# A change to a kernel

A Trainium2 kernel in Tile for eight cores. Each change is traced through the code before it is run; then its result is given, and at the end why.

## The inputs

From the reference program:

~~~python
kernel_name = 'mk_adaln_d1_jaxref_r4_824275'
~~~

The reference program's inputs, by name, type and shape, before any split over the cores:

~~~text
L0_attn_x: bfloat16 [8, 512, 256]
L0_attn_W_attn: bfloat16 [256, 768]
L0_attn_b_attn: bfloat16 [768]
L0_attn_W_proj: bfloat16 [256, 256]
L0_attn_b_proj: bfloat16 [256]
L0_attn_bias_table: bfloat16 [32, 16]
L0_ffn_Wg: bfloat16 [8, 256]
L0_ffn_W1: bfloat16 [8, 512, 256]
L0_ffn_b1: bfloat16 [8, 512]
L0_ffn_A1: bfloat16 [8, 16, 256]
L0_ffn_B1: bfloat16 [8, 512, 16]
L0_ffn_W2: bfloat16 [8, 256, 512]
L0_ffn_b2: bfloat16 [8, 256]
L0_ffn_A2: bfloat16 [8, 16, 512]
L0_ffn_B2: bfloat16 [8, 256, 16]
L0_ffn_W3: bfloat16 [8, 512, 256]
L0_ffn_b3: bfloat16 [8, 512]
L0_ffn_A3: bfloat16 [8, 16, 256]
L0_ffn_B3: bfloat16 [8, 512, 16]
L0_c: bfloat16 [8, 256]
L0_wmod: bfloat16 [256, 1536]
~~~

## The kernel

This version passes the check below. Parts that the changes do not touch are left out, as marked.

~~~python
import math
import numpy as np
import concourse.bass as bass
from concourse import mybir
from concourse.kernels.custom_comms.operand import DstId, remote_transfer
from concourse.libnrt import PhysicalAddress, get_dma_mask_from_physical, logical_to_physical_core_id
_AX = ("core_a", "core_b", "hbm")
F32 = mybir.dt.float32
FR = mybir.dt.float32r
BF = mybir.dt.bfloat16
U32 = mybir.dt.uint32
I32 = mybir.dt.int32
F16 = mybir.dt.float16
AF = mybir.ActivationFunctionType
ALU = mybir.AluOpType
T = 512
NE = 8
GROUPS = [list(range(8))]
def input_shard_spec():
    s = {"L0_attn_x": (_AX, None, None), "L0_c": (_AX, None)}
    for n in ("W1", "A1", "B1", "W2", "A2", "B2", "W3", "A3", "B3"):
        s["L0_ffn_" + n] = (_AX, None, None)
    return s
def _bucket_diff():
    d = np.arange(384) - 127
    rp = np.maximum(d, 0)
    big = 16 + (np.log(np.maximum(rp, 1).astype(np.float32) / 16) / math.log(8) * 16).astype(np.int32)
    b = np.where(rp < 16, rp, np.minimum(big, 31))
    m = np.zeros((32, 384), np.float32)
    m[b, np.arange(384)] = 1.0
    m[31] -= 1.0
    return m
def kernel(tc, ins, outs):
    nc = tc.nc
    V, S, G, PE, SP = nc.vector, nc.scalar, nc.gpsimd, nc.tensor, nc.sync
    I = {k.replace("L0_", ""): v for k, v in ins.items()}
# ... lines 37 to 40 left out
    for p in range(128):
        cst_np[p, 128 + (p // 16) % 2] = 0.25
        cst_np[p, 132 + p // 32] = 1.0 if p % 32 == 16 else 0.0
    cst_np[:, 136:144] = np.arange(8)
    for p in range(128):
# ... lines 46 to 51 left out
    vec_d = nc.dram_tensor("vecbias", [16, 384], F32)
    raw_d = nc.dram_tensor("rawbias", [16, 384], F32)
    ET = mybir.EngineType
# ... lines 55 to 57 left out
    ):
        ps_pool = tc.psum_pool(name="ps", bufs=1)
        PS = ps_pool.__enter__()
        def ps_s():
            return PS.tile([128, 2, 512], F32, name="s", tag="s", bufs=3)
        def ps_sb():
            return PS.tile([128, 2048], BF, name="sb", tag="s", bufs=3)
        def ps_y():
            return PS.tile([128, 512], F32, name="y", tag="y", bufs=2)
        def ps_yb():
            return PS.tile([128, 1024], BF, name="yb", tag="y", bufs=2)
        ps_m = ps_y
        cache = {}
        def ct(shape, dt, name):
            if name not in cache:
                cache[name] = C.tile(shape, dt, name=name)
            return cache[name]
        att_pool = tc.sbuf_pool(name="att", bufs=1)
        A = att_pool.__enter__()
        def at(shape, dt, name):
            return A.tile(shape, dt, name=name)
# ... lines 79 to 94 left out
        w1 = A.tile([128, 4, 256], BF, name="w1", tag="w1")
# ... lines 96 to 105 left out
        w3 = A.tile([128, 4, 256], BF, name="w3", tag="w3")
# ... lines 107 to 114 left out
        def vcols(i0, ni, c0, nc_):
            return bass.AP(tensor=vbase.tensor, offset=vbase.offset + 2048 * i0 + c0,
                           ap=[list(vbase.ap[0]), [1024, 2 * ni], [288, 4], [128, 2], [1, nc_]])
# ... lines 118 to 135 left out
        def layernorm_stats(src, name, adds=True):
            st = ct([128, 4, 6], F32, name + "st")
            mv = ct([128, 4, 2], F32, name + "mv")
            rs = ct([128, 4], F32, name + "rs")
            for tb in range(4):
                V.bn_stats(out=st[:, tb, :], in_=src[:, tb, :])
            for tb in range(4):
                V.bn_aggr(out=mv[:, tb, :], in_=st[:, tb, :])
            V.tensor_scalar(rs[:], mv[:, :, 1], 1e-5, None, ALU.add)
            S.activation(rs[:], rs[:], AF.Ln)
            S.activation(rs[:], rs[:], AF.Exp, scale=-0.5)
            return mv, rs
        def warm(n, wps=None):
            if wps is None:
                wps = ps_s()[:, 0, :]
            for _ in range(n):
                PE.matmul(wps.rearrange("p (a b) -> p a b", a=4), wz[:], wz[:].unsqueeze(1).broadcast_to((128, 4, 128)),
                          start=True, stop=True)
# ... lines 154 to 178 left out
        rok = ct([128, 4, 16], F32, "rok")
        okc = ct([128, 2], F32, "okc")
        bad = ct([128, 2], BF, "bad")
        V.memset(bad[:], 0.0)
        V.tensor_scalar(rok[0:32, 0, :], tbl[:], -10.0, None, ALU.is_ge)
        V.scalar_tensor_tensor(rok[0:32, 1, :], tbl[:], 10.0, rok[0:32, 0, :], ALU.is_le, ALU.mult, accum_out=okc[0:32, 1:2])
        V.tensor_scalar(bad[0:32, 1:2], okc[0:32, 1:2], 15.5, 512.0, ALU.is_lt, ALU.mult)
        S.dma_start(out=vec_d[:, :], in_=bex[:])
        E = at([128, 16, 256], F32, "E")
# ... lines 188 to 197 left out
        xn = A.tile([128, 4, 256], FR, name="xn", tag="xn")
# ... lines 199 to 205 left out
        def mod_cols(a0, blks):
            mps = ps_m()
            for a, blk in enumerate(blks):
                for m in range(2):
                    o = 2 * (2 * (a0 + a) + m)
                    for k in range(2):
                        PE.matmul(mps[:, o:o + 2], wm[:, k, blk * 256 + m * 128: blk * 256 + m * 128 + 128],
                                  shl[:, k, :], start=(k == 0), stop=(k == 1))
            V.tensor_copy(mcs[:, 4 * a0:4 * a0 + 8], mps[:, 4 * a0:4 * a0 + 8])
            mc2 = mcs[:].rearrange("p (a t) -> p a t", t=2)[:, 2 * a0:2 * a0 + 4, :]
            V.tensor_tensor(mcol[:, 2 * a0:2 * a0 + 4], mc2[:, :, 0], mc2[:, :, 1], ALU.add)
            V.tensor_scalar(mcol[:, 2 * a0 + 2:2 * a0 + 4], mcol[:, 2 * a0 + 2:2 * a0 + 4], 1.0, None, ALU.add)
        sa = lambda k: mcol[:, k:k + 1]
        ca = lambda k: mcol[:, 2 + k:3 + k]
        sb_ = lambda k: mcol[:, 4 + k:5 + k]
        cb = lambda k: mcol[:, 6 + k:7 + k]
        lbT = at([16, 1280], BF, "lbT")
        mine = at([128, 3072], BF, "mine")
        def lora_t(i0, i1):
            btp = ps_sb()
            for i in range(i0, i1):
                PE.transpose(btp[0:16, 128 * i:128 * i + 128], lb[:, i, :], idb[:])
            S.copy(lbT[:, 0:512], btp[0:16, 0:512])
            S.copy(lbT[:, 512:1280], btp[0:16, 512:1280])
        def prep13(wi, w):
            p = ps_s()
            for k in range(2):
                for hb in range(4):
                    PE.matmul(p[:, k, 128 * hb:128 * hb + 128], w[:, hb, 128 * k:128 * k + 128], idb[:],
                              start=(hb == 0), stop=False, skip_group_check=True)
                PE.matmul(p[:, k, :], la[:, 256 * wi + 128 * k:256 * wi + 128 * k + 128], lbT[:, 512 * wi:512 * wi + 512],
                          start=False, stop=True, skip_group_check=True)
            return lambda eng: eng(mine[:, wi * 1024:wi * 1024 + 1024], p[:].rearrange("p k f -> p (k f)"))
        def prep2(hh):
            p = ps_y()
            for h2 in range(2):
                hb = 2 * hh + h2
                for db in range(2):
                    PE.matmul(p[:, 256 * h2 + 128 * db:256 * h2 + 128 * db + 128],
                              w2[:, db, 128 * hb:128 * hb + 128],
                              idb[:], start=(h2 == 0 and db == 0), stop=False, skip_group_check=True)
                PE.matmul(p[:, 256 * h2:256 * h2 + 256], la[:, 512 + 128 * hb:512 + 128 * hb + 128],
                          lbT[:, 1024:1280], start=False, stop=(h2 == 1), skip_group_check=True)
            V.tensor_copy(mine[:, 2048 + 512 * hh:2048 + 512 * hh + 512], p[:])
        bvc = at([128, 2, 128], BF, "bvc")
        bpv = at([128, 256], F32, "bpv")
        def gate_row(a):
# ... lines 253 to 261 left out
            gsg = W.tile([128, T], F32, name="gsg", tag="ysb")[:, 0:256]
            gmn = W.tile([128, T], F32, name="gmn", tag="ysb")[:, 0:256]
# ... lines 264 to 284 left out
        hT = A.tile([128, 2, T], FR, name="hT", tag="hT")
        hTr = ct([128, 2, T], FR, "hTr")
        rev = lambda ap: ap.rearrange("p (i c) -> p i c", i=4)[:, :, ::-1]
        for k in range(2):
            V.tensor_scalar(hT[:, k, :], hps[k][:], ca(k), sa(k), ALU.mult, ALU.add)
# ... lines 290 to 298 left out
        def k_proj(b):
            pk = ps_y()
            for k in (1, 0):
                PE.matmul(pk[:], wa_r[:, k, 256 + 128 * b:256 + 128 * b + 128], hTr[:, k, :], start=(k == 1), stop=(k == 0))
            S.activation(kT[b][:], pk[:], AF.Identity, bias=bqk[:, 2 + b:3 + b])
        def q_proj(b):
            pq = ps_y()
            for k in range(2):
                PE.matmul(pq[:], wa_r[:, k, 128 * b:128 * b + 128], hT[:, k, :], start=(k == 0), stop=(k == 1))
            V.tensor_scalar(qm[0][b][:], pq[:], bqk[:, b:b + 1], msk[:, 0:1], ALU.add, ALU.mult)
            S.activation(qm[1][b][:], pq[:], AF.Identity, scale=msk[:, 1:2], bias=bq1[:, b:b + 1])
        k_proj(0)
        q_proj(0)
        for a in range(2):
            pv = ps_s()
            for c in range(2):
                for k in range(2):
                    PE.matmul(pv[:, 0, 256 * c:256 * c + 256], hTr[:, k, 128 * (2 * a + c):128 * (2 * a + c) + 128],
                              wa_r[:, k, 512:768], start=(k == 0), stop=(k == 1))
            (V.tensor_copy if a else S.copy)(vcols(2 * a, 2, 0, 16),
                                             pv[:, 0, :].rearrange("q (cb j p d) -> q cb j p d", j=4, p=2, d=16))
        mod_cols(2, (3, 4))
# ... lines 321 to 344 left out
        def send_weights():
            with tc.collective(replica_groups=GROUPS, shared_outs=[every[:]], sems=1) as cc:
                (recv,) = cc.sems
                inc = cc.remote_dma_broadcast_einops(every[:], mine[:], remote_sem=recv, repeat="R p f -> S p R f")
                cc.wait_inc(recv, inc, acquire=[every[:]])
        V.tensor_copy(bvc[:], bqk[:, 4:6].unsqueeze(2).broadcast_to((128, 2, 128)))
        def v_bias():
            p = ps_y()
            for b in range(2):
                PE.matmul(p[:, 0:256], bvc[:, b, :], wpn[:, b, :], start=(b == 0), stop=(b == 1))
            V.tensor_tensor(bpv[:], p[:, 0:256], bpb[:], ALU.add)
        def gate_fold():
            G.tensor_tensor(wp_r[:], wp[:], ga.unsqueeze(1).broadcast_to((128, 4, 256)), ALU.mult)
        def small_t():
            b13p = ps_yb()
            PE.transpose(b13p[:, 0:64], b13[:], idb[0:64, 0:64])
            for k in range(2):
                PE.transpose(b13p[:, 64 + 8 * k:72 + 8 * k], wg[:, 128 * k:128 * k + 128], idb[0:8, 0:8])
                PE.transpose(b13p[:, 80 + 8 * k:88 + 8 * k], b2[:, 128 * k:128 * k + 128], idb[0:8, 0:8])
            V.tensor_copy(b13c[:], b13p[:, 0:64])
            V.tensor_copy(wgT[:], b13p[:, 64:80].rearrange("p (k e) -> p k e", k=2))
            V.tensor_copy(b2c[:], b13p[:, 80:96].rearrange("p (k e) -> p k e", k=2))
        yn2 = [A.tile([128, 2, T], FR, name=f"yn{a}", tag=t) for a, t in enumerate(("xn", "hT"))]
        yn = [yn2[Q // 2][:, Q % 2, :] for Q in range(4)]
        rr = ct([128, 256], F32, "rr")
        def gate_resid():
            G.tensor_tensor(rr[:], bpv[:], ga, ALU.mult)
            V.scalar_tensor_tensor(wp_r[0:32, 0, :], rr[0:32, :], msk[0:32, 4:5], wp_r[0:32, 0, :].bitcast(F32),
                                   ALU.mult, ALU.add)
        small_t()
        pairs = []
        for b in range(2):
            for p in range(2):
                for i in (0, 1):
                    pairs.append((b, p, i))
                if p == 0:
                    pairs.append((b, None, 2))
        NP = len(pairs)
        yps, pts, seen = {}, {}, {}
        def qk_exp(n):
            b, p, kind = pairs[n]
            sps = [ps_s() for _ in range(2)]
            def qk(g, par, i, o, w):
                PE.matmul(sps[g // 2][:, g % 2, o:o + w], kT[b][32 * g:32 * g + 32, 128 * i:128 * i + 128],
                          qm[par][b][32 * g:32 * g + 32, 128 * i:512], start=True, stop=True)
            for (i, o, w) in {0: [(0, 0, 512)], 1: [(3, 384, 128), (1, 0, 384)], 2: [(2, 0, 256), (2, 256, 256)]}[kind]:
                for g in range(4):
                    qk(g, o // 256 if kind == 2 else p, i, o, w)
            for u in range(2):
                pt = W.tile([128, 2, 512], FR, name="pt", tag="pt", bufs=5)
                pts[n, u] = pt
                S.activation(pt[:], sps[u][:], AF.Exp)
                if n == 0:
                    (k_proj if u == 0 else q_proj)(1)
        def pv_unit(n, u):
            b, p, kind = pairs[n]
            pt = pts.pop((n, u))
            for par in ((0, 1) if p is None else (p,)):
                if (b, par) not in yps:
                    yps[b, par] = ps_y()
            if kind == 0:
                todo = [(p, 0, 0, 512)]
            elif kind == 1:
                todo = [(p, 1, 0, 384), (p, 3, 384, 128)]
            else:
                todo = [(0, 2, 0, 256), (1, 2, 256, 256)]
            for (par, i, o, w) in todo:
                for gi in range(2):
                    g = 2 * u + gi
                    first, last = seen.setdefault((b, par), [0, 16])
                    seen[b, par][0] += 1
                    PE.matmul(yps[b, par][:, 128 * i:512], vp[:, i, 8 * b + 2 * g + par, :], pt[:, gi, o:o + w],
                              start=(first == 0), stop=(first == 15), skip_group_check=True)
        def mults(n, u):
            b, p, kind = pairs[n]
            pt = pts[n, u]
            ptf = pt[:].bitcast(F32)
            h0 = 8 * b + 4 * u
            if kind == 2:
                Eq = E[:, h0:h0 + 4, :].rearrange("p (a h) c -> p a (h c)", a=2)
                G.tensor_tensor(pt[:, 1, :], ptf[:, 1, :], Eq[:, 1, :], ALU.mult)
                V.tensor_tensor(pt[:, 0, :], ptf[:, 0, :], Eq[:, 0, :], ALU.mult)
                return
            Eh = E[:, h0 + p:h0 + p + 3:2, :]
            if kind == 1:
                G.tensor_tensor(pt[:, :, 384:512], ptf[:, :, 384:512], Eh[:, :, 0:128], ALU.mult)
            V.tensor_tensor(pt[:, :, 0:256], ptf[:, :, 0:256], Eh, ALU.mult)
        class Post:
            def __init__(self, b, p):
                self.Q, self.y = 2 * b + p, yps[b, p]
            def copy(self):
                self.ysb = W.tile([128, T], FR, name="ysb", tag="ysb")
                V.tensor_copy(self.ysb[:], self.y[:])
            def rowsum(self):
                for tb in range(4):
                    PE.matmul(self.y[:, 4 * tb:4 * tb + 4], self.ysb[:, 128 * tb:128 * tb + 128], selL[:],
                              start=True, stop=True)
            def recip(self):
                rl = rla[:, self.Q, :]
                V.reciprocal(rl, self.y[:, 0:16])
                self.rb = W.tile([128, 16, 32], FR, name="rb", tag="rb")
                V.tensor_copy(self.rb[:], rl.unsqueeze(2).broadcast_to((128, 16, 32)))
            def spread(self):
                for tb in range(4):
                    PE.matmul(self.y[:, 128 * tb:128 * tb + 128],
                              self.rb[:, 4 * tb:4 * tb + 4, :].rearrange("p a b -> p (a b)"), idr[:],
                              start=True, stop=True)
            def scale(self):
                V.tensor_tensor(yn[self.Q], self.ysb[:].bitcast(F32), self.y[:], ALU.mult)
        fill = {0: [v_bias, gate_fold, lambda: prep2(0)], 1: [lambda: prep2(1)], 2: [send_weights],
                3: [gate_resid], 5: [gb_cols]}
        prev = None
        for n in range(NP):
            qk_exp(n)
            if prev:
                prev.rowsum()
                prev.recip()
            new = None
            if n >= 2:
                b, p, kind = pairs[n - 2]
                pv_unit(n - 2, 1)
                if kind == 2 or (kind == 1 and p == 1):
                    new = Post(b, 0 if kind == 2 else 1)
                    new.copy()
            mults(n, 0)
            if prev:
                prev.spread()
                prev.scale()
            mults(n, 1)
            if n >= 1:
                pv_unit(n - 1, 0)
            prev = new
            for f in fill.get(n, []):
                f()
        prev.rowsum()
        prev.recip()
        pv_unit(NP - 2, 1)
        pv_unit(NP - 1, 0)
        prev.spread()
        prev.scale()
        pv_unit(NP - 1, 1)
        pjs = ps_s()[:, 0, :], ps_s()[:, 0, :]
        wt = ps_s()[:, 0, :]
        pj = [pjs[tb // 2][:, 256 * (tb % 2):256 * (tb % 2) + 256] for tb in range(4)]
        def proj(Q, tb):
            PE.matmul(pj[tb], yn[Q][:, 128 * tb:128 * tb + 128], wp_r[:, Q, :], start=False,
                      stop=(Q == 3 and tb % 2 == 1), skip_group_check=True)
        for tb in range(4):
            PE.matmul(pj[tb], idb[:], x_sb[:, tb, :], start=(tb % 2 == 0), stop=False, skip_group_check=True)
        y, y2 = yps[1, 1], ps_y()
        ysb = W.tile([128, T], FR, name="ysb", tag="ysb")
        rbl = W.tile([128, T], F32, name="rbl", tag="rb")
        hc = [slice(256 * hh, 256 * hh + 256) for hh in range(2)]
        for hh in range(2):
            S.copy(ysb[:, hc[hh]], y[:, hc[hh]])
        for hh in range(2):
            PE.matmul(y2[:, hc[hh]], selB[:], ysb[:, hc[hh]], start=True, stop=True)
            for tb in (0, 1) if hh == 0 else ():
                proj(0, tb)
        for tb in range(4):
            PE.matmul(y[:, 4 * tb:4 * tb + 4], ysb[:, 128 * tb:128 * tb + 128], selL[:], start=True, stop=True)
        for Q in range(3):
            for tb in (2, 3) if Q == 0 else range(4):
                proj(Q, tb)
        for hh in range(2):
            c = hc[hh]
            S.activation(rbl[:, c], y2[:, c], AF.Ln)
            S.activation(rbl[:, c], rbl[:, c], AF.Exp, scale=-1.0)
            V.tensor_tensor(yn[3][:, c], ysb[:, c].bitcast(F32), rbl[:, c], ALU.mult)
            if hh == 0:
                V.reciprocal(rla[:, 3, :], y[:, 0:16])
        warm(2, wt)
        for tb in range(4):
            proj(3, tb)
        att_pool.__exit__(None, None, None)
        moe_pool = tc.sbuf_pool(name="moe", bufs=1)
        M = moe_pool.__enter__()
        def mt(shape, dt, name):
            if name not in cache:
                cache[name] = M.tile(shape, dt, name=name)
            return cache[name]
        st = ct([128, 4, 6], F32, "l2st")
        mv = ct([128, 4, 2], F32, "l2mv")
        rs = ct([128, 4], F32, "l2rs")
        nm = ct([128, 4], F32, "l2nm")
        tri = mt([128, 256], BF, "tri")
        SP.dma_start(out=tri[:], in_=tri_d[:, :])
        io2 = mt([128, 1024], F16, "io2")
        SP.dma_start(out=io2[:], in_=io2_d[:, :].broadcast_to((128, 1024)))
        ones = tri[:, 128:256]
        xn2 = mt([128, 4, 256], F32, "xn2")
        xnb = mt([128, 4, 256], BF, "xnb")
        x1 = mt([128, 4, 256], F32, "x1")
        h2f = mt([128, 2, T], FR, "h2f")
        a1s = [mt([128, 512], BF, f"a1{a}") for a in range(4)]
        yts = [mt([128, 2, 512], BF, f"yts{a}") for a in range(4)]
        rI = mt([128, 4, 144], BF, "rI")
        hg = mt([128, 2, 1536], BF, "hg")
        oall = mt([128, 8, 1024], BF, "oall")
        m8 = mt([128, 4, 8], F32, "m8")
        i8 = ct([128, 4, 8], U32, "i8")
        idx = ct([128, 4, 2], F32, "idx")
        oh01 = mt([128, 2, 4, 8], F32, "oh01")
        c01 = mt([128, 2, 4, 8], F32, "c01")
        ohx = mt([128, 4, 16], BF, "ohx")
        wgt = ct([128, 2, 4], F32, "wgt")
        pr = mt([128, 2, 4, 8], F32, "pr")
        s12 = mt([128, 2, 4], F32, "s12")
        nm2 = mt([128, 4], F32, "nm2")
        dd = mt([128, 4], F32, "dd")
        cnt = mt([128, 18], F32, "cnt")
        nmx = mt([1, 1], F32, "nmx")
        ri = mt([1, 24], I32, "ri")
        Pm = mt([128, 4, 1024], BF, "Pm")
        CH = ((0, 512), (512, 512))
        def onehot(q, tb):
            o, w = CH[q]
            ab = M.tile([128, w], F16, name="ab", tag="ab", bufs=4)
            S.activation(ab[:], io2[:, o:o + w], AF.Abs, bias=nm2[:, tb:tb + 1])
            V.tensor_scalar(Pm[:, tb, o:o + w], ab[:], dd[:, tb:tb + 1], None, ALU.is_equal)
        def gather(q, psum):
            o, w = CH[q]
            gp = psum(), psum()
            for tb in range(4):
                for k in range(2):
                    PE.matmul(gp[k][:, 0:w], xnb[:, tb, 128 * k:128 * k + 128], Pm[:, tb, o:o + w],
                              start=(tb == 0), stop=(tb == 3))
            V.tensor_scalar(hg[:, 0, o:o + w], gp[0][:, 0:w], cb(0), sb_(0), ALU.mult, ALU.add)
            S.activation(hg[:, 1, o:o + w], gp[1][:, 0:w], AF.Identity, scale=cb(1), bias=sb_(1))
        def route(pjs, pj, first):
            for tb in range(4):
                V.bn_stats(out=st[:, tb, :], in_=pj[tb])
            for tb in range(4):
                V.bn_aggr(out=mv[:, tb, :], in_=st[:, tb, :])
            V.tensor_scalar(rs[:], mv[:, :, 1], 1e-5, None, ALU.add)
            S.activation(rs[:], rs[:], AF.Ln)
            S.activation(rs[:], rs[:], AF.Exp, scale=-0.5)
            V.scalar_tensor_tensor(nm[:], mv[:, :, 0], -1.0, rs[:], ALU.mult, ALU.mult)
            for tb in range(4):
                if tb < 2:
                    S.activation(xn2[:, tb, :], pj[tb], AF.Identity, scale=rs[:, tb:tb + 1], bias=nm[:, tb:tb + 1])
                else:
                    V.tensor_scalar(xn2[:, tb, :], pj[tb], rs[:, tb:tb + 1], nm[:, tb:tb + 1], ALU.mult, ALU.add)
            G.tensor_copy(xnb[:], xn2[:])
            if first:
                V.tensor_scalar(rok[:], rla[:], 1e-30, None, ALU.is_ge)
                V.scalar_tensor_tensor(rok[:], rla[:], 1e20, rok[:], ALU.is_le, ALU.mult, accum_out=okc[:, 0:1])
                V.tensor_scalar(bad[:, 0:1], okc[:, 0:1], 63.5, 512.0, ALU.is_lt, ALU.mult)
            hp2 = ps_y(), ps_y()
            warm(12 * first, wt)
            for tb in (0, 2, 1, 3):
                for k in range(2):
                    PE.transpose(hp2[k][:, 128 * tb:128 * tb + 128], xn2[:, tb, 128 * k:128 * k + 128], idf)
            V.tensor_scalar(h2f[:, 0, :], hp2[0][:], cb(0), sb_(0), ALU.mult, ALU.add)
            S.activation(h2f[:, 1, :], hp2[1][:], AF.Identity, scale=cb(1), bias=sb_(1))
            S.preload_act_table_set("silu_and_others")
            for a in range(2):
                S.copy(x1[:, 2 * a:2 * a + 2, :].rearrange("p t d -> p (t d)"), pjs[a])
            if first:
                for t in a1s + yts:
                    G.memset(t[:], 0.0)
                G.tensor_copy(rI[:, :, 0:128], idb[:].unsqueeze(1).broadcast_to((128, 4, 128)))
                G.memset(hg[:, :, 1024:], 0.0)
                SP.dma_start(out=oall[:], in_=every[:].rearrange("p r f -> p (r f)")[:, 0:8192].rearrange("p (r f) -> p r f", r=8))
            warm(4 * first, wt)
            lgp = ps_y()
            for tb in range(4):
                for k in range(2):
                    PE.matmul(lgp[:, 8 * tb:8 * tb + 8], h2f[:, k, 128 * tb:128 * tb + 128], wgT[:, k, :],
                              start=(k == 0), stop=(k == 1))
            lg = lgp[:, 0:32].rearrange("p (a e) -> p a e", a=4)
            for tb in range(4):
                V.max(m8[:, tb, :], lg[:, tb, :])
            for tb in range(4):
                V.max_index(i8[:, tb, :], m8[:, tb, :], lg[:, tb, :])
            V.tensor_copy(idx[:], i8[:, :, 0:2])
            io8b = io8.unsqueeze(1).unsqueeze(1).broadcast_to((128, 2, 4, 8))
            idxb = idx[:].rearrange("p t k -> p k t").unsqueeze(3).broadcast_to((128, 2, 4, 8))
            V.tensor_tensor(oh01[:], io8b, idxb, ALU.is_equal)
            V.tensor_tensor(c01[:], io8b, idxb, ALU.is_gt)
            V.tensor_tensor(ohx[:, :, 8:16], oh01[:, 0], oh01[:, 1], ALU.add)
            V.tensor_tensor(ohx[:, :, 0:8], c01[:, 0], c01[:, 1], ALU.add)
            V.tensor_tensor(wgt[:, 1, :], m8[:, :, 0], m8[:, :, 1], ALU.subtract)
            warm(6 * first, wt)
            rt = ps_y()
            PE.matmul(rt[:, 0:32], tri[:, 0:128], ohx[:, :, 8:16], start=True, stop=False, skip_group_check=True)
            for tb in range(3):
                PE.matmul(rt[:, 8 * tb + 8:32], ones, ohx[:, tb, 8:16].unsqueeze(1).broadcast_to((128, 3 - tb, 8)),
                          start=False, stop=False, skip_group_check=True)
            for tb in range(4):
                PE.matmul(rt[:, 0:32], ones, ohx[:, tb, 0:8].unsqueeze(1).broadcast_to((128, 4, 8)),
                          start=False, stop=(tb == 3), skip_group_check=True)
            for tb in range(4):
                PE.matmul(rt[:, 32:48], ones, ohx[:, tb, :], start=(tb == 0), stop=(tb == 3), skip_group_check=True)
            PE.matmul(rt[:, 48:50], ones, bad[:], start=True, stop=True, skip_group_check=True)
            V.tensor_tensor(pr[:], oh01[:], rt[:, 0:32].rearrange("p (t e) -> p t e", t=4).unsqueeze(1)
                            .broadcast_to((128, 2, 4, 8)), ALU.mult)
            V.tensor_reduce(s12[:], pr[:], mybir.AxisListType.X, ALU.add)
            V.scalar_tensor_tensor(nm2[:], s12[:, 0, :], -1.0, s12[:, 1, :], ALU.mult, ALU.subtract)
            V.tensor_tensor(dd[:], s12[:, 0, :], s12[:, 1, :], ALU.subtract)
            V.scalar_tensor_tensor(dd[:], dd[:], -1.0, dd[:], ALU.mult, ALU.max)
            V.tensor_scalar(s12[:], s12[:], 2.0, None, ALU.mult)
            V.tensor_scalar(Pm[:, 3, 0:512], io2[:, 0:512], s12[:, 0, 3:4], None, ALU.is_equal)
            V.scalar_tensor_tensor(Pm[:, 3, 0:512], io2[:, 0:512], s12[:, 1, 3:4], Pm[:, 3, 0:512], ALU.is_equal, ALU.add)
            for tb in range(3):
                onehot(0, tb)
            V.tensor_copy(cnt[:], rt[:, 32:50])
            V.tensor_scalar(ri[:, 8:16], cnt[0:1, 8:16], 1.0, None, ALU.max)
            V.tensor_reduce(nmx[:], cnt[0:1, 8:18], mybir.AxisListType.X, ALU.max)
            V.tensor_copy(ri[:, 0:8], cnt[0:1, 0:8])
            V.tensor_scalar(ri[:, 16:17], nmx[:], 256.0, None, ALU.is_le)
            for tb in range(3):
                onehot(1, tb)
            warm(4 * first, wt)
            gather(0, ps_y)
            S.activation(wgt[:, 1, :], wgt[:, 1, :], AF.Tanh, scale=0.5)
        route(pjs, pj, True)
        ok = nc.values_load(ri[0:1, 16:17], min_val=0, max_val=1)
        gate = mt([128, 4, 8], F32, "gate")
        o_sb = mt([128, 4, 256], BF, "o_sb")
        ob = o_sb[:].rearrange("p a d -> p (a d)")
        ps_pool.__exit__(None, None, None)
        def sparse(cap):
            with tc.sbuf_pool(name="sparse", bufs=1) as D, tc.psum_pool(name="ps2", bufs=1) as PS2:
                nb = 3 if cap == 256 else 2
                hps = [PS2.tile([128, 512], F32, name=f"hp{a}") for a in range(6 - nb)]
                def ps_b():
                    return PS2.tile([128, 512], F32, name="b", tag="b", bufs=nb)
                def halves():
                    if cap == 256:
                        t = ps_b()
                        return t[:, 0:256], t[:, 256:512]
                    return ps_b()[:], ps_b()[:]
                accp = [PS2.tile([128, 512], F32, name=f"acc{a}") for a in range(2)]
                Gt = D.tile([128, 8, 4, 144], BF, name="Gt")
                yT = D.tile([128, 2, 1024 + cap], BF, name="yT")
                if cap == 256:
                    ys = D.tile([128, 8, 256], BF, name="ys")[:]
                else:
                    ys = W.tile([128, 2, 512], FR, name="pt", tag="pt", bufs=5)[:].bitcast(BF).rearrange("p a (b c) -> p (a b) c", b=4)
                wsl = D.tile([128, 8], F32, name="wsl")
                mem = D.tile([128, 8, 16], F32, name="mem")
                me1 = D.tile([128, 8, 8], F32, name="me1")
                me2 = D.tile([128, 8, 8], F32, name="me2")
                end = D.tile([128, 8], F32, name="end")
                g_e, hge, offs = {}, {}, {}
                reason = "slots and counts are computed here: 1024 slots in all, an expert has at most cap"
                def lengths(e):
                    n = nc.values_load(ri[0:1, 8 + e:9 + e], engines=(ET.PE, ET.Activation), min_val=1, max_val=cap,
                                       skip_runtime_bounds_check_because=reason)
                    r = []
                    for eng in (PE, S):
                        sr = eng.shape_register(e % 2)
                        eng.move_shape([sr], [[(1, n)]])
                        r.append(sr)
                    return r
                def pick(e):
                    if e == 0:
                        hge[e] = hg[:, :, 0:cap]
                        return
                    offs[e] = nc.values_load(ri[0:1, e:e + 1], engines=(ET.Pool, ET.DVE) if e == NE - 1 else (ET.Pool,), min_val=0, max_val=min(1024, cap * e),
                                             skip_runtime_bounds_check_because=reason)
                    t = D.tile([128, 2, cap], BF, name="hge", tag="hge", bufs=7)
                    G.tensor_copy(t[:], hg[:, :, bass.ds(offs[e], cap)])
                    hge[e] = t[:]
                def s1_unit(e, hb, srp, sra):
                    i = 4 * e + hb
                    if cap == 256:
                        hp = hps[i % 3][:, 0:256], hps[i % 3][:, 256:512]
                    else:
                        hp = hps[2 * (i % 2)][:], hps[2 * (i % 2) + 1][:]
                    for w in range(2):
                        for k in range(2):
                            c = 1024 * w + 512 * k + 128 * hb
                            if i < len(hps):
                                PE.matmul(hp[w], every[:, e, c:c + 128], hge[e][:, k, :], start=(k == 0), stop=(k == 1))
                            else:
                                PE.matmul(hp[w].shape_from_register(srp), every[:, e, c:c + 128],
                                          hge[e][:, k, :].shape_from_register(srp), start=(k == 0), stop=(k == 1))
                    a1 = a1s[hb][:, 0:cap]
                    S.activation(a1.shape_from_register(sra), hp[0].shape_from_register(sra), AF.Silu,
                                 bias=b13c[:, 4 * e + hb:4 * e + hb + 1])
                    V.scalar_tensor_tensor(g_e[e][:, hb, :], hp[1], b13c[:, 32 + 4 * e + hb:33 + 4 * e + hb], a1,
                                           ALU.add, ALU.mult)
                def s2(e, srp, sra):
                    yp = halves()
                    for k in range(2):
                        if k:
                            yield
                        for hb in range(4):
                            c = 2048 + 256 * hb + 128 * k
                            PE.matmul(yp[k].shape_from_register(srp), every[:, e, c:c + 128],
                                      g_e[e][:, hb, :].shape_from_register(srp), start=(hb == 0), stop=(hb == 3))
                    t = yts[e % 4][:, :, 0:cap]
                    for k in range(2):
                        S.activation(t[:, k, :].shape_from_register(sra), yp[k].shape_from_register(sra), AF.Identity,
                                     scale=gbc[:, k:k + 1], bias=b2c[:, k, e:e + 1])
                    (V if e == NE - 1 else G).tensor_copy(yT[:, :, bass.ds(offs[e], cap)] if e else yT[:, :, 0:cap], t)
                    yield
                def slot_t(j):
                    for a in range(2):
                        gp = ps_b()
                        for t2 in range(2):
                            tb = 2 * a + t2
                            PE.matmul(gp[:, 144 * t2:144 * t2 + 144], Pm[:, tb, 128 * j:128 * j + 128], rI[:, tb, :],
                                      start=True, stop=True)
                        src = gp[:, 0:288].rearrange("p (t c) -> p t c", t=2)
                        if a:
                            V.tensor_copy(Gt[:, j, 2:4, :], src)
                        else:
                            S.copy(Gt[:, j, 0:2, :], src)
                    jk = D.tile([128, 4, 16], F32, name="jk", tag="jk", bufs=2)
                    V.scalar_tensor_tensor(jk[:], Gt[:, j, :, 128:144], 1.0,
                                           mem[:, j, :].unsqueeze(1).broadcast_to((128, 4, 16)),
                                           ALU.mult, ALU.mult, accum_out=wsl[:, j:j + 1])
                def members():
                    V.tensor_scalar(wgt[:, 0, :], wgt[:, 1, :], 0.5, 0.5, ALU.mult, ALU.add)
                    V.tensor_scalar(wgt[:, 1, :], wgt[:, 1, :], -0.5, 0.5, ALU.mult, ALU.add)
                    V.tensor_tensor(oh01[:], oh01[:], wgt[:].unsqueeze(3).broadcast_to((128, 2, 4, 8)), ALU.mult)
                    V.tensor_tensor(gate[:], oh01[:, 0], oh01[:, 1], ALU.add)
                    V.tensor_tensor(end[:], cnt[:, 0:8], cnt[:, 8:16], ALU.add)
                    sid = cst[:, 272:280].unsqueeze(2).broadcast_to((128, 8, 8))
                    V.tensor_tensor(me1[:], sid, cnt[:, 0:8].unsqueeze(1).broadcast_to((128, 8, 8)), ALU.is_ge)
                    V.tensor_tensor(me2[:], sid, end[:].unsqueeze(1).broadcast_to((128, 8, 8)), ALU.is_ge)
                    for hl in range(2):
                        V.tensor_tensor(mem[:, :, 8 * hl:8 * hl + 8], me1[:], me2[:], ALU.subtract)
                    gv = rI[:, :, 128:144].rearrange("p t (h e) -> p h t e", h=2)
                    V.tensor_copy(gv[:, 0], gate[:])
                    V.tensor_tensor(gv[:, 1], gate[:], gv[:, 0], ALU.subtract)
                def warm2(n):
                    t = ps_b()
                    for _ in range(n):
                        PE.matmul(t[:].rearrange("p (a b) -> p a b", a=4), wz[:], wz[:].unsqueeze(1).broadcast_to((128, 4, 128)),
                                  start=True, stop=True)
                def rest():
                    gather(1, ps_b)
                    for e in range(2, NE):
                        pick(e)
                pick(0)
                pick(1)
                st2 = lambda j: (lambda: slot_t(j))
                units = {0: [lambda: onehot(1, 3), rest], 1: [members], 2: [st2(0)],
                         3: [st2(1), st2(2)], 4: [st2(3), st2(4)], 5: [st2(5), st2(6)], 6: [st2(7)], 7: []}
                prev = iter(())
                for e in range(NE):
                    if cap == 256:
                        g_e[e] = D.tile([128, 4, cap], BF, name="g_e", tag="g_e", bufs=2)[:]
                    else:
                        g_e[e] = W.tile([128, 2, 512], FR, name="pt", tag="pt", bufs=5)[:].bitcast(BF).rearrange("p a (b c) -> p (a b) c", b=2)
                    fs = list(units[e])
                    sr = lengths(e)
                    for hb in range(4):
                        s1_unit(e, hb, *sr)
                        if hb >= 2:
                            next(prev, None)
                        if hb % 2 and fs:
                            fs.pop(0)()
                    for f in fs:
                        f()
                    prev = s2(e, *sr)
                for _ in prev:
                    pass
                warm2(4)
                for j in range(8):
                    tp = PS2.tile([128, 1024], BF, name="bt", tag="b", bufs=nb)
                    for k in range(2):
                        PE.transpose(tp[:, 128 * k:128 * k + 128], yT[:, k, 128 * j:128 * j + 128], idb[:])
                    if j % 2:
                        S.activation(ys[:, j, :], tp[:, 0:256], AF.Copy, scale=wsl[:, j:j + 1])
                    else:
                        V.tensor_scalar(ys[:, j, :], tp[:, 0:256], wsl[:, j:j + 1], None, ALU.mult)
                for a in range(2):
                    for j in range(8):
                        for t2 in range(2):
                            PE.matmul(accp[a][:, 256 * t2:256 * t2 + 256], Gt[:, j, 2 * a + t2, 0:128], ys[:, j, :],
                                      start=(j == 0 and t2 == 0), stop=(j == 7 and t2 == 1), skip_group_check=True)
                    V.tensor_tensor(o_sb[:, 2 * a:2 * a + 2, :], accp[a][:].rearrange("p (t d) -> p t d", t=2),
                                    x1[:, 2 * a:2 * a + 2, :], ALU.add)
        def true_max_attention():
            with tc.sbuf_pool(name="safe", bufs=1) as F:
                S.preload_act_table_set("natural_log_exp_and_others")
                oh2 = F.tile([32, 384], BF, name="oh2")
                SP.dma_start(out=oh2[:], in_=oh_d[:, :])
                wv = F.tile([128, 2, 256], BF, name="wv")
                SP.dma_start(out=wv[:], in_=I["attn_W_attn"][:, 512:768].rearrange("(k p) o -> p k o", p=128))
                wvr = F.tile([128, 2, 256], FR, name="wvr")
                V.tensor_copy(wvr[:], wv[:])
                bp = ps_y()
                PE.matmul(bp[0:16, 0:384], tbl[:], oh2[:], start=True, stop=True)
                raw = F.tile([16, 384], F32, name="raw")
                V.tensor_copy(raw[:], bp[0:16, 0:384])
                V.memset(raw[:, 0:127], -3e38)
                SP.dma_start(out=raw_d[:, :], in_=raw[:])
                rb = raw_d[:, :]
                vs = W.tile([128, 2, 512], FR, name="pt", tag="pt", bufs=5)[:].bitcast(F32).rearrange("p a (b c) -> p (a b) c", b=2)
                for i in range(4):
                    pv = ps_y()
                    for k in range(2):
                        PE.matmul(pv[:, 0:256], hTr[:, k, 128 * i:128 * i + 128], wvr[:, k, :],
                                  start=(k == 0), stop=(k == 1))
                    V.tensor_copy(vs[:, i, :], pv[:, 0:256])
                vq = F.tile([128, 4, 4, 128], FR, name="vq")
                V.memset(vq[:].bitcast(F32), 0.0)
                for j in range(4):
                    V.memset(vq[:, :, j, 32 * j + 16:32 * j + 17].bitcast(F32), 1.0)
                yf = F.tile([128, 4, T], FR, name="yf")
                L = F.tile([128, T], F32, name="L")
                P = F.tile([128, T], F32, name="P")
                PT = F.tile([128, 4, 128], FR, name="PT")
                m, l = F.tile([128, 1], F32, name="m"), F.tile([128, 1], F32, name="l")
                EB = W.tile([128, 2, 512], FR, name="pt", tag="pt", bufs=5)[:].bitcast(F32).rearrange("p a (b c) -> p (a b) c", b=2)
                for b in range(2):
                    for p in range(2):
                        for j in range(4):
                            h = 8 * b + 2 * j + p
                            V.tensor_copy(vq[:, :, j, 32 * j:32 * j + 16], vs[:, :, 16 * h:16 * h + 16])
                            SP.dma_start(out=EB[:, j, :], in_=bass.AP(tensor=rb.tensor, offset=384 * h,
                                                                      ap=[[1, 128], [1, 256]]))
                        for tb in range(4):
                            n = 128 * (tb + 1)
                            ya = ps_y()
                            for j in range(4):
                                r = slice(32 * j, 32 * j + 32)
                                sc = ps_s()[:, 0, :]
                                PE.matmul(sc[:, 0:n], qm[p][b][r, 128 * tb:128 * tb + 128], kT[b][r, 0:n],
                                          start=True, stop=True)
                                V.tensor_copy(L[:, 0:n], sc[:, 0:n])
                                for i in range(max(tb - 1, 0), tb + 1):
                                    c = slice(128 * i, 128 * i + 128)
                                    u = 128 * (tb - i)
                                    V.tensor_tensor(L[:, c], L[:, c], EB[:, j, u:u + 128], ALU.add)
                                V.tensor_reduce(m[:], L[:, 0:n], mybir.AxisListType.X, ALU.max)
                                V.tensor_scalar(L[:, 0:n], L[:, 0:n], m[:], None, ALU.subtract)
                                S.activation(P[:, 0:n], L[:, 0:n], AF.Exp)
                                V.tensor_reduce(l[:], P[:, 0:n], mybir.AxisListType.X, ALU.add)
                                V.reciprocal(l[:], l[:])
                                V.tensor_scalar(P[:, 0:n], P[:, 0:n], l[:], None, ALU.mult)
                                pt = ps_s()[:, 0, :]
                                for i in range(tb + 1):
                                    PE.transpose(pt[:, 128 * i:128 * i + 128], P[:, 128 * i:128 * i + 128], idf)
                                V.tensor_copy(PT[:].rearrange("p i c -> p (i c)")[:, 0:n], pt[:, 0:n])
                                for i in range(tb + 1):
                                    PE.matmul(ya[:, 0:128], vq[:, i, j, :], PT[:, i, :], start=(j == 0 and i == 0),
                                              stop=(j == 3 and i == tb))
                            V.tensor_copy(yf[:, 2 * b + p, 128 * tb:128 * tb + 128], ya[:, 0:128])
                rs_ = ps_s()[:, 0, :], ps_s()[:, 0, :]
                rj = [rs_[tb // 2][:, 256 * (tb % 2):256 * (tb % 2) + 256] for tb in range(4)]
                for tb in range(4):
                    PE.matmul(rj[tb], idb[:], x_sb[:, tb, :], start=(tb % 2 == 0), stop=False, skip_group_check=True)
                    for Q in range(4):
                        PE.matmul(rj[tb], yf[:, Q, 128 * tb:128 * tb + 128], wp_r[:, Q, :], start=False,
                                  stop=(Q == 3 and tb % 2 == 1), skip_group_check=True)
                route(rs_, rj, False)
        with tc.If(ok > 0) as cmp:
            sparse(256)
        with cmp.Else():
            V.tensor_reduce(nmx[:], cnt[0:1, 16:18], mybir.AxisListType.X, ALU.max)
            V.tensor_scalar(ri[:, 17:18], nmx[:], 1.0, None, ALU.is_ge)
            redo = nc.values_load(ri[0:1, 17:18], min_val=0, max_val=1)
            with tc.If(redo > 0):
                with tc.psum_pool(name="ps3", bufs=1) as PS:
                    true_max_attention()
            sparse(512)
        early.__exit__(None, None, None)
        NCH = 2
        CW = 1024 // NCH
        with tc.collective(replica_groups=GROUPS, shared_outs=[oall[:]], sems=NCH) as cc:
            for arm in tc.SwitchCoreId([mybir.EngineType.Pool], n=128):
                first = arm.logical - arm.logical % 8
                rank = arm.logical % 8
                src_p = int(arm) % 128
                dst_p = logical_to_physical_core_id(first, arm.node_id_4, trn_type="TRN2")
                pa = PhysicalAddress.from_phys(dst_p)
                mask = get_dma_mask_from_physical(src_p, dst_p)
                for ch in range(NCH):
                    cc.remote_dma_fused([remote_transfer(
                        dst_ids=[DstId(rid=pa.rid, pnc=pa.pnc)], dma_engine_mask=mask, remote_sem=cc.sems[ch].sem,
                        src=ob[:, CW * ch:CW * ch + CW], dst=oall[:, rank, CW * ch:CW * ch + CW])])
                if rank == 0:
                    for ch in range(NCH):
                        tot = sum(bin(get_dma_mask_from_physical(
                            logical_to_physical_core_id(first + r, arm.node_id_4, trn_type="TRN2"), dst_p)).count("1")
                            for r in range(8))
                        cc.wait_inc(cc.sems[ch], tot, acquire=[oall[:, :, CW * ch:CW * ch + CW]])
        for ch in range(NCH):
            for r in range(8):
                (SP if r % 2 else S).dma_start(
                    out=outs[0][r].rearrange("(tb p) d -> p tb d", p=128)[:, 2 * ch:2 * ch + 2, :],
                    in_=oall[:, r, CW * ch:CW * ch + CW].rearrange("p (tb d) -> p tb d", d=256))
        moe_pool.__exit__(None, None, None)
~~~

## The check

Each version is built for the chip and then run in the instruction-level simulator with its race detector on. The run must end, and the outputs must be finite and agree with the reference within bounds. A version can fail by a data race, a semaphore race, a deadlock, NaN or inf, wrong values, a read of memory that it has not written, or a refusal by the build. The simulator fills memory that was never written with NaN and refuses most reads of bytes that still belong to an earlier tile. Tile gives a tile its slot at its first write; tiles of one tag take their slots in the order in which the code first writes them, while other ready work may be reordered; a deadlock over slots is found when the kernel is built.

## Change 1, to the kernel above

~~~diff
--- before.py
+++ after.py
@@ -510,7 +510,7 @@
             c = hc[hh]
             S.activation(rbl[:, c], y2[:, c], AF.Ln)
             S.activation(rbl[:, c], rbl[:, c], AF.Exp, scale=-1.0)
-            V.tensor_tensor(yn[3][:, c], ysb[:, c].bitcast(F32), rbl[:, c], ALU.mult)
+            V.scalar_tensor_tensor(yn[3][:, c], ysb[:, c].bitcast(F32), 3.0, rbl[:, c], ALU.mult, ALU.mult)
             if hh == 0:
                 V.reciprocal(rla[:, 3, :], y[:, 0:16])
         warm(2, wt)
@@ -589,7 +589,7 @@
             if first:
                 V.tensor_scalar(rok[:], rla[:], 1e-30, None, ALU.is_ge)
                 V.scalar_tensor_tensor(rok[:], rla[:], 1e20, rok[:], ALU.is_le, ALU.mult, accum_out=okc[:, 0:1])
-                V.tensor_scalar(bad[:, 0:1], okc[:, 0:1], 63.5, 512.0, ALU.is_lt, ALU.mult)
+                V.tensor_scalar(bad[:, 0:1], okc[:, 0:1], 100.0, 512.0, ALU.is_lt, ALU.mult)
             hp2 = ps_y(), ps_y()
             warm(12 * first, wt)
             for tb in (0, 2, 1, 3):
~~~

### Trace

1. Hunk 1, in the `hh` loop of the last attention block: the VectorE product into `yn[3][:, c]` becomes `scalar_tensor_tensor` with an immediate 3.0; same SBUF operands `ysb` and `rbl`, same columns, no new tile. Hunk 2, in `route` under `if first`: the threshold on `okc[:, 0:1]` goes from 63.5 to 100.0; the output is `bad[:, 0:1]`.

2. Hunk 1, legality. Both tensor inputs are in SBUF at partition 0 over 128 partitions, and 3.0 is an immediate. The output is float32r, as in `gate_resid`, where `scalar_tensor_tensor` writes `wp_r`. The Trainium skill's hang rule needs inputs starting in different quadrants; both start in quadrant 0. The instruction is legal.

3. Hunk 1, value. `yn[3]` becomes three times the normalised head group and enters `pj` through `proj(3, tb)`. With nothing else changed, x1, routing and outputs would be wrong. Who replaces that result? This depends on hunk 2.

4. Hunk 2 by hand. `rok` is [128, 4, 16], so each `okc[p, 0]` sums 64 zeros or ones and is at most 64. `64 < 100.0` always holds, so `bad[:, 0]` is 512 everywhere. `PE.matmul(rt[:, 48:50], ones, bad[:], ...)` gives 128 * 512 = 65536, copied to `cnt[:, 16]`. `nmx` is then at least 65536, `is_le 256` gives `ri[16] = 0`, and `ok = 0` on every core.

5. The Else arm. It takes the maximum of `cnt[0:1, 16:18]`, 65536, so `ri[17] = 1` and `redo = 1`, within `max_val=1`. `true_max_attention` therefore always runs, followed by `sparse(512)`. Does it read `yn`? Its projection uses `yf[:, Q, ...]`, `wp_r` and `x_sb`; the factor 3 is not read.

6. Bias and mask in the fallback. `EB[q, c] = raw[h, q + c]`. Keys are reversed in each block, so the distance is 128(tb-i) + q - 127 + c, and index q + c + u is that plus 127. The largest index is 127 + 255 = 382 < 384. Indices below 127 hold -3e38, which masks future keys and stays finite after `m` is subtracted. Older blocks get no addition, which agrees with `m[31] -= 1.0`.

7. Values in the fallback. `vs` comes from the reversed `hTr`, matching `kT`. Head `8*b + 2*j + p` sits at rows 32j to 32j+15, and row 32j+16 is 1.0, so `yf` there is the sum of P, 1. Row 16 of Q=0 carries the `rr` term that `gate_resid` put in `wp_r`; the V bias is in `bpv`. Trips: tb=0 has n=128 and one block; tb=3 has n=512, u=128 and 0 for i=2 and 3. `P` and `PT` are written over 0:n before being read.

8. PSUM in the fallback. `as PS` rebinds the name that `ps_s` and `ps_y` read, so they use `ps3`: 3 * 2 + 2 = 8 banks. `ya` opens once at j=0, i=0 and closes at j=3, i=tb; intervening products use `s` tiles in other banks. No group clears another.

9. Second `route(rs_, rj, False)`. It rewrites x1, xnb, oh01, s12, nm2, dd, cnt, `ri[0:17]`, Pm, the first half of hg, and `wgt[:, 1, :]` from m8 before a fresh Tanh. Is state kept by `first` missing? `a1s`, `yts`, `rI` and `hg[:, :, 1024:]` keep their first-pass writes; `bad` is still needed and written; `warm(0, wt)` issues nothing.

10. `sparse(512)`. `hg` slices reach 1024 + 512 = 1536, its width. For i < 4 the `hps` products are full width, covering both pairs before VectorE's full reads. `a1s` and `yts` were zeroed, so the tails are finite. `yT` holds 1536 columns; ascending expert copies replace earlier tails and cover 0 to 1023. With `nb = 2`, `halves` takes two `b` tiles; the second is written at hb=3 before that trip's `slot_t`, and `s2` releases both after its activations. No cycle shows.

11. DRAM round trip: `raw_d` is written from `raw` and read through an AP on the same tensor, so the dependency tracker has the tensor to order on. The `EB` rewrites and their VectorE readers use one tile. The allocations of `qm`, `kT`, `x_sb`, `tbl` and `wp_r` are left out; no printed line shows them freed before this use.

12. Weighing: the tripled product is certain, but `ok = 0` and `redo = 1` are also certain and discard it. The riskiest newly executed access is the `EB` read of `raw_d`, closed by the 382 bound and the tensor dependency. Remaining doubt lies in hidden allocations on an arm now executed. The forecast is a pass, with outputs from the recomputed attention.

Verdict before the run: it passes the check (chance of passing: 84 in 100).

### Result

The version read memory that it had not written, or went out of bounds.

~~~text
concourse.bass_interp.WorkerFailure: Worker process crashed during simulation: 1 (exit code 1), 2 (exit code 1), 3 (exit code 1), 4 (exit code 1), 5 (exit code 1), 6 (exit code 1), 7 (exit code 1), 8 (exit code 1)
Worker 1 raised RuntimeError: Attempt to read data for sbuf tensor hg_780 (id: 126) accessed memory that's potentially conflicting with
- vp_138 (line 78, id: 20)
(The other workers' errors are in this exception's `raised`, and on stderr.)
~~~

## Trying a fix

The message says that a read through hg_780 touched bytes still belonging to vp_138, an earlier tile, so those bytes of hg were never written. Change 1's 100.0 threshold makes ok 0 and runs sparse(512), whose early pick(1) then shows a slip already in the kernel. By then gather(0, ps_y) has written columns 0:512 and the memset 1024:1536. Columns 512:1024 come only from gather(1, ps_b) in rest, called at e=0, hb=3. pick(1) copies 512 columns from offs[1], which may reach 512, so any positive offset enters the gap. At cap 256 the same copy ends by 512. A repair has to put pick(1) after gather(1) at cap 512. Moving it into rest supplies that, still before expert 1; later picks already follow the gather.

~~~diff
--- before.py
+++ after.py
@@ -779,8 +779,9 @@
                 def rest():
                     gather(1, ps_b)
-                    for e in range(2, NE):
+                    for e in range(2 if cap == 256 else 1, NE):
                         pick(e)
                 pick(0)
-                pick(1)
+                if cap == 256:
+                    pick(1)
                 st2 = lambda j: (lambda: slot_t(j))
                 units = {0: [lambda: onehot(1, 3), rest], 1: [members], 2: [st2(0)],
~~~

At cap 512 all 1536 columns of hg are written before any dynamic copy, and hge[1] still exists before s1_unit(1). The seven hge tiles fit their seven buffers in the same order, and no PSUM tile is added, so no slot cycle is expected. The refused read lies after the recomputed attention, whose accesses therefore likely ran. The remaining risk is a wrong value or an unwritten read later in sparse(512); its tails, widths and expert order appear sound. Chance of passing: 88 in 100.

The patched version passed the check.

The run confirms that filling columns 512 to 1023 before expert 1's copy clears the refused read, and that the recomputed attention and `sparse(512)` give outputs within bounds; the patched version was not run on a chip. The patch cures the fault and keeps both hunks. It gives up, at cap 512, the early issue of `pick(1)`, which was never sound there; cap 256 keeps its order. No printed line shows another place to mend.

## Why change 1 failed

The deciding rule comes from the check: the simulator refuses most reads of bytes that still belong to an earlier tile, also in the columns of a full-width slice that later products leave unused. In the If arm `ok` means that no expert's count is above 256, so `pick(1)`, with `offs[1]` at most 256 and a copy of 256 columns, stayed inside the first gather's columns. Which arm the earlier passing run took is not printed.

On a chip the stale columns reach real results only if `offs[1] + n` for expert 1 exceeds 512, since its products take only `n` columns. The counts are not printed, so harm in this run is not settled (not run).

The trace in hindsight. Step 10 went wrong: "`hg` slices reach 1024 + 512 = 1536, its width." That tests the bound and takes every column as written by the first copy.

Step 9 already listed the two written parts, "the first half of hg" and `hg[:, :, 1024:]`, and left the gap between them unasked. Its word "half" is also false: `gather(0, ps_y)` writes 512 of the 1536 columns, a third. Its bare `Pm` claims too much as well: `route` never writes `Pm[:, 3, 512:1024]`, which `onehot(1, 3)` writes in `sparse` before `gather(1, ps_b)`. Setting `pick(1)` against `units = {0: [lambda: onehot(1, 3), rest], ...}` would have shown the read issued before the gather.

Step 12 then named `EB` as the riskiest access, though this slice was the read whose columns 512 to 1023 had no prior writer. Steps 4 and 5, that the fallback always runs and drops the factor 3, hold: the patched version keeps the factor and passes.

To carry over. When a change forces a rarely run arm with a larger capacity, recompute each dynamic slice's whole range with that capacity and name the writer of every column issued before the read, as well as checking the tensor's bound.
